# Cross-attention block followed by a block-quantised gated feed-forward layer, with residuals

A Trainium2 kernel in raw Bass, and a series of changes to it. Each change is traced through the code, then its result is given.

The kernel works on NG = 8 groups of 512 rows, each group being four tiles of 128 rows, and keeps the residual stream for all groups in `x_all`. Each engine has its own program, and semaphores alone order the engines. A first phase runs normalisation, projections, masked softmax attention, the output projection and the rounding of activations and weights in blocks of 16. A second phase runs the gate, up and down products, and rounds the hidden activations in the same way. Both phases run as software pipelines with peeled first and last steps around a hardware loop. Many buffers are doubled by group or tile parity, and the eight PSUM banks are named anew for the second phase, so that `t_bank` is `w0` and `d_bank` is `w1`.

## The inputs

The reference program's inputs, by name, type and shape:

~~~text
x: float32 [64, 64, 128]
ctx_2048: float32 [64, 64, 256]
mask_BxS2_fk1: float32 [64, 64]
L0_xattn_W_src: float32 [256, 256]
L0_xattn_b_src: float32 [256]
L0_xattn_W_tgt: float32 [128, 128]
L0_xattn_b_tgt: float32 [128]
L0_xattn_W_out: float32 [128, 256]
L0_xattn_b_out: float32 [128]
L0_ffn_w_gate: float32 [352, 128]
L0_ffn_w_up: float32 [352, 128]
L0_ffn_w_down: float32 [128, 352]
~~~

## The kernel

This version passes the check below. Parts that the changes do not touch are left out, as marked.

~~~python
from contextlib import ExitStack
import concourse.bass as bass
from concourse import mybir
F32 = mybir.dt.float32
BF16 = mybir.dt.bfloat16
ALU = mybir.AluOpType
ACT = mybir.ActivationFunctionType
AX = mybir.AxisListType
P = 128
B, S, D = 64, 64, 128
C = 256
I = 352
H, HD = 8, 16
BLK = 16
TILES = 4
GT = TILES * P
NG = B * S // GT
PAIRS = H // 2
IP = 384
NB_X, NB_H = D // BLK, I // BLK
WP = 88
WR = I // WP
WBLK = 2 * WR * NB_X
WALL = WBLK + IP // BLK
EPS = 1e-5
BIG = 1e30
FLOOR = 1.0 + 2.0 ** -20
MAGIC = 2.0 ** 22
SIXTH_UP = (1.0 + 2.0 ** -22) / 6.0
TINY, TINY_UP = 1e-12, 1e-12 * (1.0 + 2.0 ** -22)
def past(value):
    return not isinstance(value, int) or value > 0
def run_steps(eng, step):
    for k in range(2):
        step(k // 2, k % 2)
    with eng.Fori(1, NG // 2) as h:
        for par in range(2):
            step(h, par)
    for k in range(NG, NG + 2):
        step(k // 2, k % 2)
def run_lagged(eng, step, after_first=None):
    step(0, 0)
    if after_first:
        after_first()
    for k in range(1, 3):
        step(k // 2, k % 2)
    with eng.Fori(1, NG // 2 - 1) as h:
        step(h, 1)
        step(h + 1, 0)
    for k in range(NG - 1, NG + 3):
        step(k // 2, k % 2)
def on(g):
    return not isinstance(g, int) or 0 <= g < NG
def xattn_ffn(nc, x, ctxT, mask, mask_rows, WsT, bkvq, WtT, WoT, bo, wg, wu, wd, out):
    with ExitStack() as ctx:
        def sb(name, shape, dt=F32):
            return ctx.enter_context(nc.sbuf_tensor(name, shape, dt))
        def bank(name):
            return ctx.enter_context(nc.psum_tensor(name, [P, 512], F32))
        def sem(name):
            return ctx.enter_context(nc.semaphore(name))
        def sems(name, n=2):
            return [sem(f"{name}{i}") for i in range(n)]
        ident = sb("ident", [P, P])
        sel = sb("sel", [2, 2, S], BF16)
        minus_half = sb("minus_half", [P, TILES])
        wsT = sb("wsT", [P, 2, 2 * D])
        wtT = sb("wtT", [P, D])
        woT = sb("woT", [P, 2, D])
        b_kvq = sb("b_kvq", [P, 3])
        b_k, b_v, b_q = (b_kvq[:, i:i + 1] for i in range(3))
        b_out = sb("b_out", [P, 1, D])
        w_all = sb("w_all", [P, WALL, BLK])
        guT = sb("guT", [P, 2, I])
        wdT = sb("wdT", [P, 3, D])
        x_all = sb("x_all", [P, NG * TILES, D])
        xq_all = sb("xq_all", [P, NG * TILES, D])
        cT = [sb(f"cT{s}", [P, 2, GT]) for s in range(2)]
        mask_bc = [sb(f"mask_bc{s}", [P, GT]) for s in range(2)]
# ... lines 80 to 104 left out
        hh = [sb(f"hh{i}", [P, I]) for i in range(2)]
        amh, uph = sb("amh", [P, NB_H]), sb("uph", [P, NB_H])
        sch = [sb(f"sch{j}", [P, NB_H]) for j in range(TILES)]
        ivh = [sb(f"ivh{i}", [P, NB_H]) for i in range(2)]
        yh = [sb(f"yh{i}", [P, I]) for i in range(2)]
        ah = [sb(f"ah{i}", [P, I]) for i in range(2)]
# ... lines 111 to 114 left out
        y_out = [sb(f"y_out{s}", [P, TILES, D]) for s in range(2)]
        wq_am, wq_nsc, wq_up, wq_iv = (sb(n, [P, WALL]) for n in ("wq_am", "wq_nsc", "wq_up", "wq_iv"))
        wq_y, wq_a, wq_u, wq_r = (sb(n, [P, WALL, BLK]) for n in ("wq_y", "wq_a", "wq_u", "wq_r"))
        warm = sb("warm", [P, TILES])
        banks = [bank(f"bank{i}") for i in range(8)]
        sb_bank, pt_bank, av_bank = banks[0:2], banks[2:4], banks[4:6]
        w0, w1 = banks[6], banks[7]
        g_bank, u_bank, ht_bank, t_bank, d_bank = banks[0:2], banks[2:4], banks[4:6], banks[6], banks[7]
        held = {n: sem(f"held_{n}") for n in ("sp", "pool", "dve")}
        ld_w, ld_fw, ld_x, ld_c, ld_m = sem("ld_w"), sem("ld_fw"), sems("ld_x"), sems("ld_c"), sems("ld_m")
        mv_k, ld_q, out_d = sems("mv_k"), sems("ld_q"), sems("out_d")
        c_zero, c_id, k_zero, v_zero = (sem(n) for n in ("c_zero", "c_id", "k_zero", "v_zero"))
        fw_zero, w_zero, w_t, w_sb = (sem(n) for n in ("fw_zero", "w_zero", "w_t", "w_sb"))
        wam_ok, wup_ok, wiv_ok, wy_ok, wa_ok, wu_ok, wr_ok, wq_ok = (
            sem(n) for n in ("wam_ok", "wup_ok", "wiv_ok", "wy_ok", "wa_ok", "wu_ok", "wr_ok", "wq_ok"))
# ... lines 130 to 133 left out
        xnT_sb, kf_ok, qm_ok, v_sb, x1_ok = (sem(n) for n in ("xnT_sb", "kf_ok", "qm_ok", "v_sb", "x1_ok"))
        mx_ok, nmx_ok, p_ok, rd_ok, pn_ok, pT_sb, updT_sb, x2_ok = (
            sem(n) for n in ("mx_ok", "nmx_ok", "p_ok", "rd_ok", "pn_ok", "pT_sb", "updT_sb", "x2_ok"))
        stat2, aggr2, var2, rstd2, xn2_ok, am2_ok, sc2_ok, up2_ok, iv2_ok, y2_ok, a2_ok, u2_ok, r2_ok, xq_ok = (
# ... lines 138 to 148 left out
        def tiles(g, n=TILES, j=0):
            return bass.ds(g * TILES + j, n)
        block = ctx.enter_context(nc.Block())
        @block.sync
        def _(sp):
# ... lines 154 to 175 left out
            def spread_k(h, par):
                g, s = h * 2 + par, par
                sp.wait_ge(kf_ok, g + 1)
                sp.sem_inc(held["sp"], 1)
                if past((g - 1) * TILES):
                    sp.wait_ge(pe_sb, (g - 1) * TILES)
                    sp.sem_inc(held["sp"], 1)
                if isinstance(g, int) and g < 2:
                    sp.wait_ge(k_zero, 3)
                for i in range(H):
                    sp.dma_start(k_bd[s][HD * i:HD * (i + 1), i, :], kf[s][HD * i:HD * (i + 1), :]).then_inc(mv_k[s], 16)
            def ld(dst, src, s):
                sp.dma_start(dst, src).then_inc(s, 16)
            for s in range(2):
                sp.sem_inc(out_d[s], 16)
            load(0, 0)
            ld(woT[:, :, :], WoT.rearrange("(c p) o -> p c o", p=P), ld_w)
            ld(b_out[:, 0, :], bo.to_broadcast([P, D]), ld_w)
            def attn_step(h, par):
                g1 = h * 2 + par
                if on(g1):
                    if not isinstance(g1, int) or g1 + 1 < NG:
                        load_next(h, par)
                    spread_k(h, par)
            def load_next(h, par):
                load(h + par, 1 - par)
            for k in range(2):
                attn_step(0, k)
            with sp.Fori(1, NG // 2 - 1) as h:
                for par in range(2):
                    attn_step(h, par)
            for k in range(NG - 2, NG):
                attn_step(k // 2, k % 2)
            def xq_load(h, par):
                g, s = h * 2 + par, par
                sp.wait_ge(xq_ok, g + 2)
                sp.sem_inc(held["sp"], 1)
                if past(g - 1):
                    sp.wait_ge(pe_T, g - 1)
                    sp.sem_inc(held["sp"], 1)
                sp.dma_start(xqs[s][:, :, :], xq_all[:, tiles(g), :]).then_inc(ld_q[s], 16)
            def store(h, par):
                g, s = h * 2 + par, par
                sp.wait_ge(yo_ok, g + 1)
                sp.sem_inc(held["sp"], 1)
                sp.dma_start(out_tiles[:, tiles(g), :], y_out[s][:, :, :]).then_inc(out_d[s], 16)
            for k in range(4):
                xq_load(k // 2, k % 2)
            with sp.Fori(2, NG // 2) as h:
                for par in range(2):
                    xq_load(h, par)
                    store(h - 2, par)
            for k in range(NG - 4, NG):
                store(k // 2, k % 2)
            for s in range(2):
                sp.wait_ge(out_d[s], 16 * (NG // 2) + 16)
        @block.gpsimd
        def _(pool):
            pool.sem_inc(y2_ok, 1)
            pool.sem_inc(xq_ok, 1)
            nc.gpsimd.memset(ident[:, :], 0.0).then_inc(c_zero, 1)
            nc.gpsimd.memset(sel[:, :, :], 0.0).then_inc(c_zero, 1)
            nc.gpsimd.memset(minus_half[:, :], -0.5).then_inc(c_zero, 1)
            pool.wait_ge(c_zero, 3)
            nc.gpsimd.affine_select(out=ident[:, :], in_=ident[:, :], compare_op=ALU.not_equal, fill=1.0,
                                    base=0, pattern=[[-1, P]], channel_multiplier=1).then_inc(c_id, 1)
            nc.gpsimd.affine_select(out=sel[:, :, :], in_=sel[:, :, :], compare_op=ALU.not_equal, fill=1.0,
                                    base=0, pattern=[[-1, 2], [0, S]], channel_multiplier=1).then_inc(c_id, 1)
            def rstd(var_sem, var, ok, res, g):
                pool.wait_ge(var_sem, g + 1)
                nc.gpsimd.tensor_tensor(res[:, :], var[:, :], minus_half[:, :], ALU.pow).then_inc(ok, 1)
            def add_bias(g):
                pool.wait_ge(ld_w, 16 * 5)
                pool.wait_ge(xn_ok, g + 1)
                xs = x_all[:, tiles(g), :]
                nc.gpsimd.tensor_tensor(xs, xs, b_out[:, :, :].to_broadcast([P, TILES, D]), ALU.add).then_inc(xb_ok, 1)
            def mask_rows_of(h, par):
                g, s = h * 2 + par, par
                pool.wait_ge(ld_m[s], (h + 1) * 32)
                if past((g - 1) * TILES):
                    pool.wait_ge(pe_sb, (g - 1) * TILES)
                pool.sem_inc(held["pool"], 1)
                nc.gpsimd.tensor_scalar(neg_mask[s][:, :, :], mask_b[s][:, :, :], BIG, -BIG,
                                        ALU.mult, ALU.add).then_inc(nm_ok, 1)
            def y_of(g):
                pool.wait_ge(iv2_ok, g + 1)
                if past(g):
                    pool.wait_ge(r2_ok, g + 1)
                nc.gpsimd.tensor_tensor(y2[:, :, :], xn2[:, :, :],
                                        iv2[:, :].unsqueeze(2).to_broadcast([P, TILES * NB_X, BLK]),
                                        ALU.mult).then_inc(y2_ok, 1)
            def xq_of(g):
                pool.wait_ge(r2_ok, g + 2)
                nc.gpsimd.tensor_tensor(xq_all[:, tiles(g), :].rearrange("p t (n k) -> p (t n) k", k=BLK),
                                        r2[:, :, :],
                                        sc2[:, :].unsqueeze(2).to_broadcast([P, TILES * NB_X, BLK]),
                                        ALU.mult).then_inc(xq_ok, 1)
            def normalise_probs(n, j):
                pool.wait_ge(rd_ok, n + 1)
                p3 = prob[j][:, :].rearrange("p (h s) -> p h s", h=H)
                nc.gpsimd.tensor_tensor(p3, p3, rden[j % 2][:, :].unsqueeze(2).to_broadcast([P, H, S]),
                                        ALU.mult).then_inc(pn_ok, 1)
            def attn_step(h, par):
                g1 = h * 2 + par
                g2, g4 = g1 - 1, g1 - 3
                for j in range(TILES):
                    if lagged(g2, g2 * TILES + j - 1):
                        normalise_probs(g2 * TILES + j - 1, (j - 1) % TILES)
                    if j == 0 and on(g4):
                        rstd(var2, ve2, rstd2, rs2, g4)
                    if j == 1 and on(g1 + 1):
                        rstd(var1, ve1, rstd1, rs1, g1 + 1)
                    if j == 1 and on(g1):
                        mask_rows_of(h, par)
                    if j == 2 and on(g4):
                        y_of(g4)
                    if j == 3 and on(g1 + 1):
                        add_bias(g1 + 1)
                    if j == 3 and on(g4):
                        xq_of(g4)
            def weights_y():
                pool.wait_ge(wiv_ok, 1)
                nc.gpsimd.tensor_tensor(wq_y[:, :, :], w_all[:, :, :],
                                        wq_iv[:, :].unsqueeze(2).to_broadcast([P, WALL, BLK]), ALU.mult).then_inc(wy_ok, 1)
            def weights_scaled():
                pool.wait_ge(wr_ok, 1)
                nc.gpsimd.tensor_tensor(w_all[:, :, :], wq_r[:, :, :],
                                        wq_nsc[:, :].unsqueeze(2).to_broadcast([P, WALL, BLK]), ALU.mult).then_inc(wq_ok, 1)
            rstd(var1, ve1, rstd1, rs1, 0)
            nc.gpsimd.memset(k_bd[0][:, H // 2:H, :], 0.0).then_inc(k_zero, 1)
            for s in range(2):
                nc.gpsimd.memset(val[s][:, :, :, :, :], 0.0).then_inc(v_zero, 1)
            weights_y()
            add_bias(0)
            nc.gpsimd.memset(k_bd[1][:, :, :], 0.0).then_inc(k_zero, 1)
            for i in range(2):
                nc.gpsimd.memset(hq[i][:, I:IP], 0.0).then_inc(fw_zero, 1)
            run_lagged(pool, attn_step, weights_scaled)
            def y_tile(n, i):
                pool.wait_ge(ivh_ok, n + 1)
                if past(n - 1):
                    pool.wait_ge(rh_ok, n - 1)
                nc.gpsimd.tensor_tensor(yh[i][:, :].rearrange("p (n k) -> p n k", k=BLK),
                                        hh[i][:, :].rearrange("p (n k) -> p n k", k=BLK),
                                        ivh[i][:, :].unsqueeze(2).to_broadcast([P, NB_H, BLK]),
                                        ALU.mult).then_inc(yh_ok, 1)
            def hq_tile(n, j):
                i = j % 2
                pool.wait_ge(rh_ok, n + 1)
                if past(n - 1):
                    pool.wait_ge(pe_hT, n - 1)
                nc.gpsimd.tensor_tensor(hq[i][:, 0:I].rearrange("p (n k) -> p n k", k=BLK),
                                        rh[i][:, :].rearrange("p (n k) -> p n k", k=BLK),
                                        sch[j][:, :].unsqueeze(2).to_broadcast([P, NB_H, BLK]),
                                        ALU.mult).then_inc(hq_ok, 1)
            def ffn_step(h, par):
                g = h * 2 + par
                for j in range(TILES):
                    n = g * TILES + j
                    if lagged(g, n - 2):
                        hq_tile(n - 2, (j - 2) % TILES)
                    if on(g):
                        y_tile(n, j % 2)
            run_steps(pool, ffn_step)
        @block.scalar
        def _(act):
            def xnT_evac(g, s):
                act.wait_ge(pe_xnT, g + 1)
                if past(g - 1):
                    act.wait_ge(pe_ox, g - 1)
                nc.scalar.copy(xnT[s][:, :], w0[:, :]).then_inc(xnT_sb, 1)
            def k_evac(g, h, s):
                act.wait_ge(ld_w, 16 * 5)
                act.wait_ge(pe_k, g + 1)
                if past(h):
                    act.wait_ge(mv_k[s], 16 * H * h)
                nc.scalar.activation(kf[s][:, :], w1[:, :], ACT.Identity, bias=b_k).then_inc(kf_ok, 1)
# ... lines 353 to 363 left out
            def exp(n, j):
# ... lines 365 to 370 left out
                for hd in range(H):
                    last = nc.scalar.activation(prob[j][:, hd * S:(hd + 1) * S], sb_bank[i][:, hd * S:(hd + 1) * S],
                                                ACT.Exp, bias=neg_mx[i][:, hd:hd + 1], scale=float(HD) ** -0.5,
                                                accum_out=den[i][:, hd:hd + 1])
                last.then_inc(p_ok, 1)
            def updT_evac(g, s):
                act.wait_ge(pe_av, (g + 1) * TILES)
                if past(g):
                    act.wait_ge(pe_ou, g + 1)
                nc.scalar.activation(updT[:, :], av_bank[s][:, :], ACT.Identity, bias=b_v).then_inc(updT_sb, 1)
            def probT_evac(n, i):
                act.wait_ge(pe_pt, n + 1)
                if past(n - 1):
                    act.wait_ge(pe_av, n - 1)
                nc.scalar.copy(probT[i][:, :, :].rearrange("p a t -> p (a t)"), pt_bank[i][:, :]).then_inc(pT_sb, 1)
            def y2_abs(g):
                act.wait_ge(y2_ok, g + 2)
                if past(g):
                    act.wait_ge(r2_ok, g + 1)
                nc.scalar.activation(a2[:, :, :], y2[:, :, :], ACT.Abs, scale=MAGIC).then_inc(a2_ok, 1)
            def weights_abs():
                act.wait_ge(wy_ok, 1)
                nc.scalar.activation(wq_a[:, :, :], wq_y[:, :, :], ACT.Abs, scale=MAGIC).then_inc(wa_ok, 1)
            def weight_evac(c):
                act.wait_ge(w_t, c + 1)
                if c < 2:
                    nc.scalar.copy(guT[:, c, :], w0[:, 0:I]).then_inc(w_sb, 1)
                else:
                    nc.scalar.copy(wdT[:, :, :].rearrange("p c n -> p (c n)"), w0[:, 0:IP]).then_inc(w_sb, 1)
            act.dma_start(wsT[:, :, :], WsT.rearrange("(c p) o -> p c o", p=P)).then_inc(ld_w, 16)
            act.dma_start(b_kvq[:, :], bkvq).then_inc(ld_w, 16)
            act.dma_start(wtT[:, :], WtT).then_inc(ld_w, 16)
            act.wait_ge(w_zero, 2)
            for r, w in ((0, wg), (1, wu)):
                act.dma_start(w_all[0:WP, r * WBLK // 2:(r + 1) * WBLK // 2, :].rearrange("p (r n) k -> p r (n k)", r=WR),
                              w.rearrange("(r p) k -> p r k", p=WP)).then_inc(ld_fw, 16)
            act.dma_start(w_all[:, WBLK:WBLK + NB_H, :].rearrange("p n k -> p (n k)"), wd).then_inc(ld_fw, 16)
            act.wait_ge(c_zero, 3)
            nc.scalar.activation(warm[:, :], minus_half[:, :], ACT.Exp)
            def attn_step(h, par):
                g1 = h * 2 + par
                g2, g3, g4 = g1 - 1, g1 - 2, g1 - 3
                for j in range(TILES):
                    if lagged(g2, g2 * TILES + j - 2):
                        probT_evac(g2 * TILES + j - 2, j % 2)
                    if on(g1) and j == 0:
                        xnT_evac(g1, par)
                    if on(g3) and j == 2:
                        updT_evac(g3, par)
                    if on(g2):
                        exp(g2 * TILES + j, j)
                    if on(g1) and j == 0:
                        k_evac(g1, h, par)
                    if on(g1) and j == 2:
                        v_evac(g1, par)
                    if on(g4) and j == 2:
                        y2_abs(g4)
                    if isinstance(g1, int) and g1 == NG and j < 3:
                        weight_evac(j)
            run_lagged(act, attn_step, weights_abs)
            def xqT_evac(g, s):
                act.wait_ge(pe_T, g + 1)
                if past((g - 1) * TILES):
                    act.wait_ge(pe_gu, (g - 1) * TILES)
                nc.scalar.copy(xqT[s][:, :], t_bank[:, :]).then_inc(xqT_sb, 1)
            def silu(n, i):
                act.wait_ge(pe_gu, n + 1)
                if past(n - 1):
                    act.wait_ge(h_ok, n - 1)
                nc.scalar.activation(sg[i][:, :], g_bank[i][:, 0:I], ACT.Silu).then_inc(sg_ok, 1)
            def h_abs(n, i):
                act.wait_ge(yh_ok, n + 1)
                if past(n - 1):
                    act.wait_ge(rh_ok, n - 1)
                nc.scalar.activation(ah[i][:, :], yh[i][:, :], ACT.Abs, scale=MAGIC).then_inc(ah_ok, 1)
            def hT_evac(n, i):
                act.wait_ge(pe_hT, n + 1)
                if past(n - 1):
                    act.wait_ge(pe_dn, n - 1)
                nc.scalar.copy(hT[i][:, :, :].rearrange("p c t -> p (c t)"), ht_bank[i][:, 0:IP]).then_inc(hT_sb, 1)
            xqT_evac(0, 0)
            def ffn_step(h, par):
                g = h * 2 + par
                for j in range(TILES):
                    n = g * TILES + j
                    if on(g):
                        silu(n, j % 2)
                    if lagged(g, n - 3):
                        hT_evac(n - 3, (j - 3) % 2)
                    if lagged(g, n - 1):
                        h_abs(n - 1, (j - 1) % 2)
                    if j == 1 and on(g + 1):
                        xqT_evac(g + 1, 1 - par)
            for k in range(2):
                ffn_step(0, k)
            with act.Fori(1, NG // 2 - 1) as h:
                for par in range(2):
                    ffn_step(h, par)
            for k in range(NG - 2, NG + 1):
                ffn_step(k // 2, k % 2)
        @block.vector
        def _(dve):
            dve.sem_inc(x2_ok, 1)
            dve.sem_inc(r2_ok, 1)
            nc.vector.memset(w_all[64:P, 0:WBLK, :], 0.0).then_inc(w_zero, 1)
            nc.vector.memset(w_all[:, WBLK + NB_H:WALL, :], 0.0).then_inc(w_zero, 1)
            nc.vector.memset(k_bd[0][:, 0:H // 2, :], 0.0).then_inc(k_zero, 1)
            def stats(g, st, ok):
                dve.sem_inc(held["dve"], 1)
                for j in range(TILES):
                    last = nc.vector.bn_stats(st[:, j, :], x_all[:, tiles(g, 1, j), :].rearrange("p a d -> p (a d)"))
                last.then_inc(ok, 1)
            def aggregate(g, st, mv, ve, st_ok, ag_ok, ok):
                dve.wait_ge(st_ok, g + 1)
                dve.sem_inc(held["dve"], 1)
                for j in range(TILES):
                    last = nc.vector.bn_aggr(mv[:, j, :], st[:, j, :])
                last.then_inc(ag_ok, 1)
                dve.wait_ge(ag_ok, g + 1)
                nc.vector.tensor_scalar(ve[:, :], mv[:, :, 1], EPS, None, ALU.add).then_inc(ok, 1)
            def normalise(g, mv, rs, rs_ok, dst, ok):
                dve.wait_ge(rs_ok, g + 1)
                for j in range(TILES):
                    last = nc.vector.tensor_scalar(dst(j), x_all[:, tiles(g, 1, j), :].rearrange("p a d -> p (a d)"),
                                                   mv[:, j, 0:1], rs[:, j:j + 1], ALU.subtract, ALU.mult)
                last.then_inc(ok, 1)
            def s0_stats(h, par):
                g = h * 2 + par
                dve.wait_ge(ld_x[par], (h + 1) * 16)
                stats(g, st1, stat1)
                aggregate(g, st1, mv1, ve1, stat1, aggr1, var1)
            def s0_apply(g):
                if past(g):
                    dve.wait_ge(pe_xnT, g)
                normalise(g, mv1, rs1, rstd1, lambda j: xn[:, j, :], xn_ok)
            def q_masked(g, h, s):
                dve.wait_ge(pe_q, g + 1)
                dve.wait_ge(ld_m[s], (h + 1) * 32)
                if past((g - 1) * TILES):
                    dve.wait_ge(pe_sb, (g - 1) * TILES)
                nc.vector.scalar_tensor_tensor(out=q_m[s][:, :], in0=w0[:, :], scalar=b_q,
                                               in1=mask_bc[s][:, :], op0=ALU.add, op1=ALU.mult).then_inc(qm_ok, 1)
            def x1_add(g):
                dve.wait_ge(pe_ox, g + 1)
                dve.wait_ge(xb_ok, g + 1)
                xs = x_all[:, tiles(g), :]
                nc.vector.tensor_tensor(xs, w0[:, :].rearrange("p (t d) -> p t d", t=TILES), xs, ALU.add).then_inc(x1_ok, 1)
            def x2_add(g):
                dve.wait_ge(pe_ou, g + 2)
                dve.wait_ge(x1_ok, g + 1)
                xs = x_all[:, tiles(g), :]
                nc.vector.tensor_tensor(xs, w1[:, :].rearrange("p (t d) -> p t d", t=TILES), xs, ALU.add).then_inc(x2_ok, 1)
            def row_max(n, i):
                dve.wait_ge(pe_sb, n + 1)
                nc.vector.tensor_reduce(mx[i][:, :], sb_bank[i][:, :].rearrange("p (h s) -> p h s", h=H),
                                        AX.X, ALU.max).then_inc(mx_ok, 1)
                dve.wait_ge(mx_ok, n + 1)
                if past(n - 1):
                    dve.wait_ge(p_ok, n - 1)
                nc.vector.tensor_scalar(neg_mx[i][:, :], mx[i][:, :], -float(HD) ** -0.5, None, ALU.mult).then_inc(nmx_ok, 1)
            def row_sum(n, i):
                dve.wait_ge(p_ok, n + 1)
                if past(n - 1):
                    dve.wait_ge(pn_ok, n - 1)
                nc.vector.reciprocal(rden[i][:, :], den[i][:, :]).then_inc(rd_ok, 1)
# ... lines 536 to 561 left out
            def weights_scales():
                dve.wait_ge(ld_fw, 16 * 3)
                dve.wait_ge(w_zero, 2)
                nc.vector.tensor_reduce(wq_am[:, :], w_all[:, :, :], AX.X, ALU.max,
                                        apply_absolute_value=True).then_inc(wam_ok, 1)
                dve.wait_ge(wam_ok, 1)
                nc.vector.tensor_scalar(wq_up[:, :], wq_am[:, :], SIXTH_UP, TINY_UP, ALU.mult, ALU.max).then_inc(wup_ok, 1)
                nc.vector.tensor_scalar(wq_nsc[:, :], wq_am[:, :], -1.0 / 6.0, -TINY, ALU.mult, ALU.min)
                dve.wait_ge(wup_ok, 1)
                nc.vector.reciprocal(wq_iv[:, :], wq_up[:, :]).then_inc(wiv_ok, 1)
            def weights_round():
                dve.wait_ge(wa_ok, 1)
                nc.vector.scalar_tensor_tensor(out=wq_u[:, :, :], in0=wq_a[:, :, :], scalar=FLOOR * MAGIC,
                                               in1=wq_y[:, :, :], op0=ALU.max, op1=ALU.add).then_inc(wu_ok, 1)
                dve.wait_ge(wu_ok, 1)
                nc.vector.scalar_tensor_tensor(out=wq_r[:, :, :], in0=wq_a[:, :, :], scalar=FLOOR * MAGIC,
                                               in1=wq_u[:, :, :], op0=ALU.max, op1=ALU.subtract).then_inc(wr_ok, 1)
# ... lines 579 to 605 left out
            def s3_stats(g):
                dve.wait_ge(x2_ok, g + 2)
                stats(g, st2, stat2)
                aggregate(g, st2, mv2, ve2, stat2, aggr2, var2)
            run_lagged(dve, attn_step, weights_round)
            def h_product(n, i):
                dve.wait_ge(sg_ok, n + 1)
                if past(n - 1):
                    dve.wait_ge(yh_ok, n - 1)
                nc.vector.tensor_tensor(hh[i][:, :], u_bank[i][:, 0:I], sg[i][:, :], ALU.mult).then_inc(h_ok, 1)
            def h_max(n, i):
                dve.wait_ge(h_ok, n + 1)
                nc.vector.tensor_reduce(amh[:, :], hh[i][:, :].rearrange("p (n k) -> p n k", k=BLK), AX.X, ALU.max,
                                        apply_absolute_value=True).then_inc(amh_ok, 1)
            def h_scales(n, j):
                i = j % 2
                dve.wait_ge(amh_ok, n + 1)
                if past(n - 3):
                    dve.wait_ge(hq_ok, n - 3)
                nc.vector.tensor_scalar(uph[:, :], amh[:, :], SIXTH_UP, TINY_UP, ALU.mult, ALU.max).then_inc(uph_ok, 1)
                nc.vector.tensor_scalar(sch[j][:, :], amh[:, :], -1.0 / 6.0, -TINY,
                                        ALU.mult, ALU.min).then_inc(sch_ok, 1)
                dve.wait_ge(uph_ok, n + 1)
                nc.vector.reciprocal(ivh[i][:, :], uph[:, :]).then_inc(ivh_ok, 1)
            def h_round_up(n, i):
                dve.wait_ge(ah_ok, n + 1)
                if past(n - 1):
                    dve.wait_ge(rh_ok, n - 1)
                nc.vector.scalar_tensor_tensor(out=uh[i][:, :], in0=ah[i][:, :], scalar=FLOOR * MAGIC, in1=yh[i][:, :],
                                               op0=ALU.max, op1=ALU.add).then_inc(uh_ok, 1)
            def h_round_down(n, i):
                dve.wait_ge(uh_ok, n + 1)
                if past(n - 1):
                    dve.wait_ge(hq_ok, n - 1)
                nc.vector.scalar_tensor_tensor(out=rh[i][:, :], in0=ah[i][:, :], scalar=FLOOR * MAGIC, in1=uh[i][:, :],
                                               op0=ALU.max, op1=ALU.subtract).then_inc(rh_ok, 1)
            def residual(h, par):
                g, s = h * 2 + par, par
                dve.wait_ge(pe_dn, (g + 1) * TILES)
                if not isinstance(h, int) or h > 0:
                    dve.wait_ge(out_d[s], h * 16 + 16)
                nc.vector.tensor_tensor(y_out[s][:, :, :], d_bank[:, :].rearrange("p (t d) -> p t d", t=TILES),
                                        x_all[:, tiles(g), :], ALU.add).then_inc(yo_ok, 1)
            def ffn_step(h, par):
                g = h * 2 + par
                for j in range(TILES):
                    n = g * TILES + j
                    if j == 0 and on(g - 2):
                        residual(h - 1, par)
                    if on(g):
                        h_product(n, j % 2)
                    if lagged(g, n - 2):
                        h_round_up(n - 2, j % 2)
                    if on(g):
                        h_max(n, j % 2)
                    if lagged(g, n - 2):
                        h_round_down(n - 2, j % 2)
                    if on(g):
                        h_scales(n, j)
            run_steps(dve, ffn_step)
        @block.tensor
        def _(pe):
            def xn_transpose(g):
                pe.wait_ge(xn_ok, g + 1)
                if past(g):
                    pe.wait_ge(x1_ok, g)
                for j in range(TILES):
                    last = nc.tensor.transpose(w0[:, j * P:(j + 1) * P], xn[:, j, :], ident[:, :])
                last.then_inc(pe_xnT, 1)
            def k_project(g, h, s):
                pe.wait_ge(ld_w, 16 * 5)
                pe.wait_ge(ld_c[s], (h + 1) * 16)
                if past(g - 2):
                    pe.wait_ge(x2_ok, g - 2 + 1)
                for c in range(2):
                    last = nc.tensor.matmul(w1[:, :], wsT[:, c, 0:D], cT[s][:, c, :], start=(c == 0), stop=(c == 1))
                last.then_inc(pe_k, 1)
            def q_project(g, s):
                pe.wait_ge(xnT_sb, g + 1)
                nc.tensor.matmul(w0[:, :], wtT[:, :], xnT[s][:, :], start=True, stop=True).then_inc(pe_q, 1)
            def v_project(g, s):
                pe.wait_ge(qm_ok, g + 1)
                for j in range(TILES):
                    for c in range(2):
                        last = nc.tensor.matmul(w0[:, j * P:(j + 1) * P], cT[s][:, c, j * P:(j + 1) * P],
                                                wsT[:, c, D:2 * D], start=(c == 0), stop=(c == 1))
                last.then_inc(pe_v, 1)
            def out_x(g, s):
                pe.wait_ge(v_sb, g + 1)
                for j in range(TILES):
                    last = nc.tensor.matmul(w0[:, j * P:(j + 1) * P], xnT[s][:, j * P:(j + 1) * P], woT[:, 0, :],
                                            start=True, stop=True)
                last.then_inc(pe_ox, 1)
            def scores(g, h, j, s):
# ... lines 700 to 704 left out
                if past(n - 1):
                    pe.wait_ge(p_ok, n - 1)
                nc.tensor.matmul(sb_bank[i][:, :], sel[:, :, :].rearrange("r b s -> r (b s)"),
                                 neg_mask[s][:, j:j + 1, :].to_broadcast([2, H, S]), start=True, stop=False,
# ... lines 709 to 714 left out
            def prob_transpose(n, j):
                i = j % 2
                pe.wait_ge(pn_ok, n + 1)
                if past(n - 1):
                    pe.wait_ge(pT_sb, n - 1)
                for p in range(PAIRS):
                    last = nc.tensor.transpose(pt_bank[i][:, p * P:(p + 1) * P], prob[j][:, p * P:(p + 1) * P], ident[:, :])
                last.then_inc(pe_pt, 1)
            def attend(n, g, j, s):
                pe.wait_ge(pT_sb, n + 1)
                pe.wait_ge(v_sb, g + 1)
                if j == 0 and past(g - 1):
                    pe.wait_ge(updT_sb, g - 1)
                for b in range(2):
                    for p in range(PAIRS):
# ... lines 730 to 733 left out
            def weight_transpose(c):
                if c == 0:
                    pe.wait_ge(wq_ok, 1)
                    pe.wait_ge(x1_ok, NG)
                else:
                    pe.wait_ge(w_sb, c)
                if c < 2:
                    for r in range(WR):
                        b = (c * WR + r) * NB_X
                        last = nc.tensor.transpose(w0[:, r * WP:(r + 1) * WP], w_all[0:WP, b:b + NB_X, :].rearrange(
                            "p n k -> p (n k)"), ident[0:WP, 0:WP])
                else:
                    for r in range(IP // P):
                        b = WBLK + r * NB_X
                        last = nc.tensor.transpose(w0[:, r * P:(r + 1) * P], w_all[:, b:b + NB_X, :].rearrange(
                            "p n k -> p (n k)"), ident[:, :])
                last.then_inc(w_t, 1)
            def out_upd(g):
                pe.wait_ge(updT_sb, g + 1)
                if on(g + 2):
                    pe.wait_ge(kf_ok, g + 3)
                if past(g):
                    pe.wait_ge(x2_ok, g + 1)
                for j in range(TILES):
                    last = nc.tensor.matmul(w1[:, j * P:(j + 1) * P], updT[:, j * P:(j + 1) * P], woT[:, 1, :],
                                            start=True, stop=True)
                last.then_inc(pe_ou, 1)
            pe.sem_inc(pe_ou, 1)
            pe.wait_ge(c_id, 2)
            def attn_step(h, par):
# ... lines 764 to 766 left out
                for j in range(TILES):
                    n = g2 * TILES + j
                    gl, jl, sl = (g2, j - 2, 1 - par) if j >= 2 else (g3, j + 2, par)
                    if lagged(g2, n - 2):
                        prob_transpose(n - 2, jl)
                    if on(g2):
                        scores(g2, h2, j, 1 - par)
                    if on(g1):
# ... lines 775 to 779 left out
                        if j == 2:
                            v_project(g1, par)
                    if on(g1) and j == 3:
                        out_x(g1, par)
                    if on(g3) and j == 3:
                        out_upd(g3)
                    if isinstance(g1, int) and g1 == NG and j < 3:
                        weight_transpose(j)
                    if lagged(g2, n - 2):
                        attend(n - 2, gl, jl, sl)
            run_steps(pe, attn_step)
            pe.wait_ge(fw_zero, 2)
            pe.wait_ge(p_ok, NG * TILES)
            pe.wait_ge(pT_sb, NG * TILES)
            pe.wait_ge(updT_sb, NG)
            pe.wait_ge(x2_ok, NG + 1)
            def xq_transpose(g, h, s):
                pe.wait_ge(ld_q[s], (h + 1) * 16)
                if past(g):
                    pe.wait_ge(xqT_sb, g)
                for j in range(TILES):
                    last = nc.tensor.transpose(t_bank[:, j * P:(j + 1) * P], xqs[s][:, j, :], ident[:, :])
                last.then_inc(pe_T, 1)
            def gate_up(g, j, s):
                n, i = g * TILES + j, j % 2
                if j == 0:
                    pe.wait_ge(xqT_sb, g + 1)
                if past(n - 1):
                    pe.wait_ge(h_ok, n - 1)
                for c, b in enumerate((g_bank[i], u_bank[i])):
                    last = nc.tensor.matmul(b[:, 0:I], xqT[s][:, j * P:(j + 1) * P], guT[:, c, :],
                                            start=True, stop=True)
                last.then_inc(pe_gu, 1)
            def h_transpose(n, i):
                pe.wait_ge(hq_ok, n + 1)
                if past(n - 1):
                    pe.wait_ge(hT_sb, n - 1)
                for c in range(3):
                    last = nc.tensor.transpose(ht_bank[i][:, c * P:(c + 1) * P], hq[i][:, c * P:(c + 1) * P], ident[:, :])
                last.then_inc(pe_hT, 1)
            def down(n, g, j):
                pe.wait_ge(hT_sb, n + 1)
                if j == 0:
                    if past(g):
                        pe.wait_ge(yo_ok, g)
                for c in range(3):
                    last = nc.tensor.matmul(d_bank[:, j * P:(j + 1) * P], hT[j % 2][:, c, :], wdT[:, c, :],
                                            start=(c == 0), stop=(c == 2))
                last.then_inc(pe_dn, 1)
            xq_transpose(0, 0, 0)
            pe.wait_ge(w_sb, 3)
            def ffn_step(h, par):
                g = h * 2 + par
                for j in range(TILES):
                    n = g * TILES + j
                    if on(g):
                        gate_up(g, j, par)
                    if lagged(g, n - 3):
                        h_transpose(n - 3, (j - 3) % 2)
                    if lagged(g, n - 4):
                        down(n - 4, g - 1, j)
                    if j == 1 and on(g + 1):
                        xq_transpose(g + 1, h + par, 1 - par)
            for k in range(2):
                ffn_step(0, k)
            with pe.Fori(1, NG // 2 - 1) as h:
                for par in range(2):
                    ffn_step(h, par)
            for k in range(NG - 2, NG + 1):
                ffn_step(k // 2, k % 2)
def lagged(g, n):
    return not isinstance(g, int) or 0 <= n < NG * TILES
def kernel(x, ctx_2048, mask_BxS2_fk1, L0_xattn_W_src, L0_xattn_b_src, L0_xattn_W_tgt, L0_xattn_b_tgt,
           L0_xattn_W_out, L0_xattn_b_out, L0_ffn_w_gate, L0_ffn_w_up, L0_ffn_w_down):
    import numpy as np
    import concourse.bacc as bacc
    from concourse.bass_utils import run_bass_kernel_spmd
    lay = np.ascontiguousarray
    ws = np.asarray(L0_xattn_W_src).T
    mask = np.asarray(mask_BxS2_fk1)
    arrays = {
        "x": lay(np.asarray(x).reshape(B * S, D)),
        "ctxT": lay(np.asarray(ctx_2048).reshape(B * S, C).T),
        "mask": lay(mask),
        "mask_rows": lay(mask.reshape(1, B * S)),
        "WsT": lay(ws),
        "bkvq": lay(np.concatenate([np.asarray(L0_xattn_b_src), np.asarray(L0_xattn_b_tgt)]).reshape(3, D).T),
        "WtT": lay(np.asarray(L0_xattn_W_tgt).T),
        "WoT": lay(np.asarray(L0_xattn_W_out).T),
        "bo": lay(np.asarray(L0_xattn_b_out).reshape(1, D)),
        "wg": lay(np.asarray(L0_ffn_w_gate)),
        "wu": lay(np.asarray(L0_ffn_w_up)),
        "wd": lay(np.asarray(L0_ffn_w_down)),
    }
    nc = bacc.Bacc("TRN2", target_bir_lowering=False, num_devices=1)
    args = [nc.dram_tensor(f"in_{n}", a.shape, mybir.dt.from_np(a.dtype), kind="ExternalInput").ap()
            for n, a in arrays.items()]
    out = nc.dram_tensor("out_y", (B * S, D), F32, kind="ExternalOutput").ap()
    xattn_ffn(nc, *args, out)
    r = run_bass_kernel_spmd(nc, [{f"in_{n}": a for n, a in arrays.items()}], core_ids=[0])
    return r.results[0]["out_y"].reshape(B, S, D)
~~~

## The check

Each version is built for the chip and then run in the instruction-level simulator with its race detector on. The run must end, and the outputs must be finite and agree with the reference within bounds. A version can fail by a data race (a PSUM bank conflict among them), a semaphore race, a deadlock, NaN or inf, wrong values, a read of memory that it has not written, or a refusal by the build. The simulator fills memory that was never written with NaN and refuses most reads of bytes that still belong to an earlier tile.

## Change 1, to the kernel above

~~~diff
--- before.py
+++ after.py
@@ -863,7 +863,7 @@
         "mask": lay(mask),
         "mask_rows": lay(mask.reshape(1, B * S)),
         "WsT": lay(ws),
-        "bkvq": lay(np.concatenate([np.asarray(L0_xattn_b_src), np.asarray(L0_xattn_b_tgt)]).reshape(3, D).T),
+        "bkvq": lay(np.concatenate([np.asarray(L0_xattn_b_src), np.asarray(L0_xattn_b_tgt)]).reshape(3 * D, 1)),
         "WtT": lay(np.asarray(L0_xattn_W_tgt).T),
         "WoT": lay(np.asarray(L0_xattn_W_out).T),
         "bo": lay(np.asarray(L0_xattn_b_out).reshape(1, D)),
~~~

The host now passes `bkvq` as a column of 3 * D values, where it passed a D by 3 array. Two things are to be checked: whether the source shape of the DMA into `b_kvq[:, :]` matches its [P, 3] destination, and whether `b_k`, `b_v` and `b_q` each receive, partition by partition, the bias of their own projection.

The line `act.dma_start(b_kvq[:, :], bkvq)` fills a [P, 3] tile. The concatenation behind `bkvq` holds 256 source biases and then 128 target biases, and it now lies in DRAM as [384, 1]. Both sides count 384 elements, so the transfer covers the tile and still adds 16 to `ld_w`. The shapes differ, however: the source has no rows of three. Its elements arrive in flat order, and partition p takes entries 3p, 3p + 1 and 3p + 2.

`b_k`, `b_v` and `b_q` are columns 0, 1 and 2, read as one scalar per partition in `k_evac`, `updT_evac` and `q_masked`. Partition p needs entries p, 128 + p and 256 + p. Column 0 agrees only at p = 0, column 2 only at p = 127, and column 1 nowhere, since 3p + 1 = 128 + p has no whole solution. Partition 0 of `b_v` holds entry 1, a key bias, in place of entry 128.

`updT_evac` adds that `b_v`, `out_upd` projects the sum, and `x2_add` puts it into `x_all`. The output is finite and wrong.

Verdict: it gives wrong values.

Result: the version gave wrong values.

~~~text
output 0 (64, 64, 128): relative error 3.482e-01 (under 2e-2 is asked for); farthest at (1, 12, 55): -15.899557113647461 for -26.073965072631836
~~~

## Change 2, to the kernel above

~~~diff
--- before.py
+++ after.py
@@ -818,6 +818,8 @@
                     last = nc.tensor.transpose(ht_bank[i][:, c * P:(c + 1) * P], hq[i][:, c * P:(c + 1) * P], ident[:, :])
                 last.then_inc(pe_hT, 1)
             def down(n, g, j):
+                if isinstance(n, int) and n == 0:
+                    pe.wait_ge(x2_ok, NG + 1)
                 pe.wait_ge(hT_sb, n + 1)
                 if j == 0:
                     if past(g):
@@ -826,17 +828,23 @@
                     last = nc.tensor.matmul(d_bank[:, j * P:(j + 1) * P], hT[j % 2][:, c, :], wdT[:, c, :],
                                             start=(c == 0), stop=(c == 2))
                 last.then_inc(pe_dn, 1)
+            pe.wait_ge(w_sb, 3)
             xq_transpose(0, 0, 0)
-            pe.wait_ge(w_sb, 3)
+            pe.wait_ge(fw_zero, 2)
+            pe.wait_ge(p_ok, NG * TILES)
+            pe.wait_ge(pT_sb, NG * TILES)
+            pe.wait_ge(updT_sb, NG)
             def ffn_step(h, par):
                 g = h * 2 + par
                 for j in range(TILES):
                     n = g * TILES + j
                     if on(g):
                         gate_up(g, j, par)
+                    if lagged(g, n - 4) and j > 0:
+                        down(n - 4, g - 1, j)
                     if lagged(g, n - 3):
                         h_transpose(n - 3, (j - 3) % 2)
-                    if lagged(g, n - 4):
+                    if lagged(g, n - 4) and j == 0:
                         down(n - 4, g - 1, j)
                     if j == 1 and on(g + 1):
                         xq_transpose(g + 1, h + par, 1 - par)
~~~

The tensor engine now issues `down` ahead of `h_transpose` for j > 0, waits for `w_sb` before the first `xq_transpose`, and repeats several waits. Two things are to be checked: whether `t_bank`, the same bank as `w0`, is written only after the last `weight_evac` read, and whether each `down` waits only on `hT_sb` increments reachable without the `h_transpose` now behind it.

`t_bank` and `w0` are both `banks[6]`. `weight_evac` copies out of `w0` three times, and each copy carries `then_inc(w_sb, 1)`, so `w_sb` is 3 only when the third copy has finished. `pe.wait_ge(w_sb, 3)` now stands ahead of `xq_transpose(0, 0, 0)`, the first write under the name `t_bank`. The wait can be met: the three `weight_transpose` calls come earlier on the tensor engine, and the scalar engine issues the copies before `xqT_evac(0, 0)`. The repeated waits ask for values already waited for right after `run_steps(pe, attn_step)`.

`down(n - 4, ...)` waits for `hT_sb` to reach n - 3, which is the increment of `hT_evac(n - 4)`. That copy needs `pe_hT` at n - 3, from `h_transpose(n - 4)`, issued one tile step earlier, and `pe_dn` at n - 5, from `down(n - 6)`, issued two steps earlier. Neither needs `h_transpose(n - 3)`, the call now behind. For j == 0 the old order stays. `h_transpose(n - 3)` itself waits for `hT_sb` at n - 4, which the earlier `down` has already exceeded.

Verdict: it passes the check.

Result: the version passed the check.

## Change 3, to the kernel above

~~~diff
--- before.py
+++ after.py
@@ -241,6 +241,10 @@
                                     base=0, pattern=[[-1, P]], channel_multiplier=1).then_inc(c_id, 1)
             nc.gpsimd.affine_select(out=sel[:, :, :], in_=sel[:, :, :], compare_op=ALU.not_equal, fill=1.0,
                                     base=0, pattern=[[-1, 2], [0, S]], channel_multiplier=1).then_inc(c_id, 1)
+            nc.gpsimd.memset(w_all[64:P, 0:WBLK, :], 0.0).then_inc(w_zero, 1)
+            pool.wait_ge(w_zero, 1)
+            nc.gpsimd.memset(w_all[:, WBLK + NB_H:WALL, :], 0.0).then_inc(w_zero, 1)
+            pool.wait_ge(w_zero, 2)
             def rstd(var_sem, var, ok, res, g):
                 pool.wait_ge(var_sem, g + 1)
                 nc.gpsimd.tensor_tensor(res[:, :], var[:, :], minus_half[:, :], ALU.pow).then_inc(ok, 1)
@@ -472,8 +476,6 @@
         def _(dve):
             dve.sem_inc(x2_ok, 1)
             dve.sem_inc(r2_ok, 1)
-            nc.vector.memset(w_all[64:P, 0:WBLK, :], 0.0).then_inc(w_zero, 1)
-            nc.vector.memset(w_all[:, WBLK + NB_H:WALL, :], 0.0).then_inc(w_zero, 1)
             nc.vector.memset(k_bd[0][:, 0:H // 2, :], 0.0).then_inc(k_zero, 1)
             def stats(g, st, ok):
                 dve.sem_inc(held["dve"], 1)
~~~

The two memsets that zero parts of `w_all` move from the vector engine to GpSimd, each followed by a wait on `w_zero`. Two things are to be checked: whether GpSimd reaches both memsets without needing anything queued behind the scalar engine's wait for `w_zero`, and whether the weight loads and `weights_scales` still touch `w_all` only after both memsets have completed.

Ahead of the first moved memset, GpSimd's only wait is `pool.wait_ge(c_zero, 3)`, met by its own three memsets; between the two it waits for `w_zero` at 1, met by the first. The scalar engine stops at `act.wait_ge(w_zero, 2)`, and nothing behind that wait feeds GpSimd before the memsets, so no circle forms there. The two memsets still add 2 to `w_zero`. The three `ld_fw` loads are issued after that same wait, and `weights_scales` waits for `w_zero` at 2 as well, so `w_all` is touched in the right order.

What decides is an earlier GpSimd instruction. The `affine_select` on `ident` writes 128 partitions and raises `c_id`, for which GpSimd never waits. The Trainium skill's GPSIMD page says that consecutive Pool instructions are no barrier between the eight Q7 cores, each of which serves 16 partitions of an instruction. In the `affine_select`, core 4 writes partitions 64-79. The cores' shares count from an instruction's first partition. The memset of `w_all[64:P, 0:WBLK, :]` starts at partition 64, so there core 0 writes 64-79.

Core 0 can finish its share and begin the memset while core 4 is still writing `ident`. The tensors differ, but two cores write the same 16 partitions unordered, which the race detector refuses.

Verdict: it fails with a data race.

Result: the version failed with a data race.

~~~text
RaceCondition: Serialization hazard (Pool instruction with Q7 core 4 writing SBUF partitions 64-79 then Pool instruction with Q7 core 0 writing SBUF partitions 64-79): the earlier instruction is Pool instruction #9 and engine Pool is only synchronized with Pool instructions through #7 when the current instruction issues; two Q7 cores both reading, or both writing, the same 16 SBUF partitions at the same time can corrupt data and hang the Pool engine (seen on trn2 hardware). Make the Pool engine wait for the earlier instruction's completion before it issues the current one.
Earlier instruction:
[cut]
~~~
